# A change to a kernel

A Trainium2 kernel in raw Bass. Each change is traced through the code before it is run; then its result is given, and at the end why.

## The inputs

From the reference program:

~~~python
kernel_name = 'mk_gps_d2_gnn_r16_7c58ec'
~~~

The reference program's inputs, by name, type and shape:

~~~text
x: float32 [6250, 256]
src: int32 [100000]
dst: int32 [100000]
edge_weight: float32 [100000]
L0_gnn_w1: float32 [256, 256]
L0_gnn_gamma1: float32 [256]
L0_gnn_beta1: float32 [256]
L0_gnn_w2: float32 [256, 256]
L0_gnn_eps_weight: float32 [1]
L0_gnn_gamma_h: float32 [256]
L0_gnn_beta_h: float32 [256]
L0_mix_Wq: float32 [4, 256, 256]
L0_mix_Wk: float32 [4, 256, 256]
L0_mix_Wv: float32 [4, 256, 256]
L0_mix_Wo: float32 [4, 256, 256]
L0_mix_bo: float32 [4, 256]
L0_mix_ln1_g: float32 [4, 256]
L0_mix_ln1_b: float32 [4, 256]
L0_mix_W1: float32 [4, 256, 1024]
L0_mix_b1: float32 [4, 1024]
L0_mix_W2: float32 [4, 1024, 256]
L0_mix_b2: float32 [4, 256]
L0_mix_ln2_g: float32 [4, 256]
L0_mix_ln2_b: float32 [4, 256]
L0_ffn_router_w: float32 [8, 256]
L0_ffn_w1: float32 [8, 256, 256]
L0_ffn_b1: float32 [8, 256]
L0_ffn_w2: float32 [8, 256, 256]
L0_ffn_b2: float32 [8, 256]
L1_gnn_W_layer: float32 [256, 256]
L1_gnn_b_layer: float32 [256]
L1_gnn_w_a1: float32 [1, 256]
L1_gnn_b_a1: float32 [1]
L1_gnn_w_a2: float32 [1, 256]
L1_gnn_b_a2: float32 [1]
L1_mix_ln1_g: float32 [256]
L1_mix_ln1_b: float32 [256]
L1_mix_Wx: float32 [256, 256]
L1_mix_bx: float32 [256]
L1_mix_Wq: float32 [32, 4]
L1_mix_Wk: float32 [32, 4]
L1_mix_Wv: float32 [32, 32]
L1_mix_Wo: float32 [256, 256]
L1_mix_bo: float32 [256]
L1_mix_ln2_g: float32 [256]
L1_mix_ln2_b: float32 [256]
L1_mix_W1: float32 [256, 1024]
L1_mix_b1: float32 [1024]
L1_mix_W2: float32 [1024, 256]
L1_mix_b2: float32 [256]
L1_ffn_attention_mask: float32 [8, 1, 1, 256]
L1_ffn_wr: float32 [256, 1]
L1_ffn_br: float32 [1]
L1_ffn_w1: float32 [256, 1024]
L1_ffn_b1: float32 [1024]
L1_ffn_w2: float32 [1024, 256]
L1_ffn_b2: float32 [256]
~~~

## The kernel

This version passes the check below. Parts that the changes do not touch are left out, as marked.

~~~python
from contextlib import ExitStack, contextmanager
import numpy as np
import concourse.bass as bass
from concourse import mybir
F32 = mybir.dt.float32
I32 = mybir.dt.int32
BF16 = mybir.dt.bfloat16
ALU = mybir.AluOpType
ACT = mybir.ActivationFunctionType
AX_X = mybir.AxisListType.X
ds = bass.ds
P = 128
N = 6250
D = 256
# ... lines 15 to 18 left out
NCH = N // CW
# ... lines 20 to 29 left out
class Phase:
# ... lines 31 to 36 left out
    def sb(self, name, shape, dt=F32):
        return self.ctx.enter_context(self.nc.sbuf_tensor(f"{self.name}_{name}", shape, dt))
    def ps(self, name, shape, dt=F32):
        return self.ctx.enter_context(self.nc.psum_tensor(f"{self.name}_{name}", shape, dt))
    def sem(self, name):
        s = self.nc.alloc_semaphore(f"{self.name}_{name}")
        self.sems.append(s)
        return s
# ... lines 45 to 114 left out
HB = NODES // P
PB = 4
NB = 110
# ... lines 118 to 122 left out
class Edges:
    def __init__(self, nc, scratch, keep, sums, orders, table_d):
        def sb(ctx, name, shape, dt=F32):
            return ctx.enter_context(nc.sbuf_tensor(f"edges_{name}", shape, dt))
        self.nc, self.orders, self.table_d = nc, orders, table_d
        self.place = [None, sb(keep, "place1", [P, ET], I32)]
        self.record = [None, sb(keep, "record1", [P, ET, 3])]
        self.acc, self.bucket = sb(sums, "acc", [P, HB, D + 1]), sb(scratch, "bucket", [1, NPR], I32)
        self.rec, self.idx = sb(scratch, "rec", [P, ST, 3]), sb(scratch, "idx", [P, ST], I32)
        self.one = [sb(scratch, f"one{b}", [P, 2 * PB, P]) for b in range(2)]
# ... lines 133 to 140 left out
        sem = lambda name: nc.alloc_semaphore(f"edges_{name}")
# ... lines 142 to 144 left out
        self.landed = [sem(f"landed{q}") for q in range(GR)]
        self.scaled, self.onehot, self.summed, self.added = (sem(n) for n in ("scaled", "onehot", "summed", "added"))
    def dve_rank(self, dve, v):
        vec, mask, run = self.nc.vector, self.mask, self.run
        def select(v):
            if v >= 3:
                dve.wait_ge(self.picked, v - 2)
            vec.tensor_scalar(mask[v % 3][:, :], self.hi[:, :], float(v), None, ALU.is_equal).then_inc(self.masked, 1)
# ... lines 153 to 156 left out
        if v < HB:
# ... lines 158 to 160 left out
            vec.tensor_tensor_scan(run[v % 2][:, :], mask[v % 3][:, :], mask[v % 3][:, :], self.base[:, v:v + 1], ALU.add, ALU.bypass).then_inc(self.scanned, 1)
        if v:
# ... lines 163 to 165 left out
            vec.copy_predicated(self.pos[:, :], mask[(v - 1) % 3][:, :].bitcast(mybir.dt.uint16), run[(v - 1) % 2][:, :]).then_inc(self.picked, 1)
    def dve_place(self, dve):
        vec, rank_i = self.nc.vector, self.place[1]
        dve.wait_ge(self.picked, HB)
        vec.tensor_scalar(rank_i[:, :], self.pos[:, :], -1.0, None, ALU.add).then_inc(self.placed, 1)
        dve.wait_ge(self.placed, 1)
        vec.tensor_scalar(self.lane_i[:, :], rank_i[:, :], P - 1, None, ALU.bitwise_and).then_inc(self.placed, 1)
        vec.tensor_scalar(self.tile_i[:, :], rank_i[:, :], 7, None, ALU.logical_shift_right).then_inc(self.placed, 1)
        dve.wait_ge(self.placed, 3)
        vec.scalar_tensor_tensor(rank_i[:, :], self.lane_i[:, :], float(ST), self.tile_i[:, :], ALU.mult, ALU.add).then_inc(self.placed, 1)
# ... lines 176 to 203 left out
    def pool_prepare(self, pool):
# ... lines 205 to 211 left out
        nc.gpsimd.tensor_copy(self.idx[:, :], self.rec[:, :, 1]).then_inc(self.ready, 1)
        pool.wait_ge(self.ready, GR + 1)
    def pool_gather(self, pool, n):
        if n >= GR:
            pool.wait_ge(self.summed, (n - GR + 1) * PB)
        for j in range(2 * PB):
            t = n * 2 * PB + j
            self.nc.gpsimd.indirect_dma_start(self.g[n % GR][:, j, 0:D], None, self.table_d, bass.IndirectOffsetOnAxis(self.idx[:, t:t + 1], 0)).then_inc(
                self.landed[n % GR], 16)
    def dve_select(self, dve, n):
        if n == 0:
            dve.wait_ge(self.ready, GR + 1)
        if n >= 2:
            dve.wait_ge(self.summed, (n - 1) * PB)
        T8 = 2 * PB
        self.nc.vector.tensor_tensor(self.one[n % 2][:, :, :], self.iota_t[:, None, :].to_broadcast([P, T8, P]),
                                     self.rec[:, n * T8:(n + 1) * T8, 0:1].to_broadcast([P, T8, P]), ALU.is_equal).then_inc(self.onehot, 1)
    def dve_add(self, dve, u, s_ps):
        h = dve.value_load(self.bucket[0:1, u:u + 1], min_val=0, max_val=HB - 1)
        dve.wait_ge(self.summed, u + 1)
        if u:
            dve.wait_ge(self.added, u)
        self.nc.vector.tensor_tensor(self.acc[:, ds(h, 1), :], self.acc[:, ds(h, 1), :], s_ps[u % 2][:, None, 0:D + 1], ALU.add).then_inc(self.added, 1)
    def act_scale(self, act, n):
        if n == 0:
            act.wait_ge(self.ready, GR + 1)
        act.wait_ge(self.landed[n % GR], (n // GR + 1) * (32 * PB))
# ... lines 239 to 242 left out
    def pe_sum(self, pe, u, s_ps):
        n, k = u // PB, u % PB
        if k == 0:
            pe.wait_ge(self.onehot, n + 1)
            pe.wait_ge(self.scaled, n + 1)
        if u >= 2:
            pe.wait_ge(self.added, u - 1)
        for t in range(2):
            mm = self.nc.tensor.matmul(s_ps[u % 2][:, 0:D + 1], self.one[n % 2][:, 2 * k + t, :], self.g[n % GR][:, 2 * k + t, :], start=(t == 0), stop=(t == 1))
        mm.then_inc(self.summed, 1)
def open_stage(nc, name, x_d, table_d, keys, weights, orders, edges, c_d):
    S = range(2)
    with Phase(nc, name) as ph:
# ... lines 256 to 262 left out
        ident, eps_t = ph.sb("ident", [P, P]), ph.sb("eps", [P, 1])
# ... lines 264 to 281 left out
        split, counted, summed, laid = ([ph.sem(f"{n}{s}") for s in S] for n in ("split", "counted", "summed", "laid"))
        masked, scanned, picked, placed, signed = ph.sem("masked"), ph.sem("scanned"), ph.sem("picked"), ph.sem("placed"), ph.sem("signed")
# ... lines 284 to 287 left out
        def _(sp):
# ... lines 289 to 297 left out
            for c in range(NCH):
# ... lines 299 to 306 left out
                sp.dma_start(rows_of(table_d, c), row[c % 3][:, :, :]).then_inc(row_saved[c % 3], 16)
            for s in S:
                sp.wait_ge(laid[s], 10)
                sp.dma_start(orders[s][1].rearrange("(p j) -> p j", j=PB), bucket_i[s][0:NB, :]).then_inc(saved, 16)
# ... lines 311 to 315 left out
        def _(dve):
# ... lines 317 to 362 left out
            def counts(s):
                dve.wait_ge(signed, HB * (s + 1))
# ... lines 365 to 368 left out
            def lay_out(s):
                dve.wait_ge(summed[s], 1)
# ... lines 371 to 386 left out
                nc.vector.tensor_tensor(passed[s][:, :, :], cum[s][:, None, :].to_broadcast([P, PB, HB]),
                                        number[:, :].unsqueeze(2).to_broadcast([P, PB, HB]), ALU.is_le).then_inc(laid[s], 1)
                dve.wait_ge(laid[s], 7)
                nc.vector.tensor_reduce(in_bucket[s][:, :], passed[s][:, :, :], AX_X, ALU.add).then_inc(laid[s], 1)
# ... lines 391 to 428 left out
        def _(act):
            def root(c):
# ... lines 431 to 435 left out
                nc.scalar.activation(rstd[c % 2][:, :], dev[c % 2][:, :], ACT.Exp, scale=-0.5).then_inc(inverted, 1)
            def compare(s, v):
                n = HB * s + v
                if n >= 2:
                    act.wait_ge(signed, n - 1)
                nc.scalar.activation(signs[n % 2][:, :], hi[s][:, :], ACT.Sign, bias=half[:, v:v + 1], accum_out=above[s][:, v:v + 1]).then_inc(signed, 1)
# ... lines 442 to 455 left out
        def _(pe):
            pe.wait_ge(ident_in, 16)
            def total(s):
# ... lines 459 to 462 left out
                nc.tensor.matmul(sums[s][:, 64:64 + HB], ones[:, :], count[s][:, :], start=True, stop=True).then_inc(summed[s], 1)
# ... lines 464 to 477 left out
        def _(pool):
            nc.gpsimd.memset(edges.acc[:, :, :], 0.0).then_inc(cleared, 1)
# ... lines 480 to 491 left out
class RowNorm:
    def __init__(self, nc, ph, x, ident, turned_ps, gain, offset, eps=1e-5, by_exp=False, depth=2, read=None):
        self.depth, self.read = depth, read
        self.nc, self.x, self.ident, self.ps, self.gain, self.offset, self.by_exp, self.eps = nc, x, ident, turned_ps, gain, offset, by_exp, eps
# ... lines 496 to 516 left out
    def act_root(self, act, n, b):
# ... lines 518 to 525 left out
        self.nc.scalar.activation(self.rstd[b][:, :], self.dev[b][:, :], ACT.Exp, scale=-0.5).then_inc(self.inverted, 1)
    def dve_norm(self, dve, n, b):
# ... lines 528 to 533 left out
        if self.read is not None:
            dve.wait_ge(self.read, n + START - self.depth + 1)
# ... lines 536 to 555 left out
def attend_rows(nc, name, span, edges, first, x_d, qT_d, mixer, c_d, gain_d, offset_d, wq_d, wk_d, wv_d, wo_d, bo_d):
    KH, KP, R, scale = 2, P, 32, 32 ** -0.25
    NQ = D // R
    with SpanPhase(nc, name, span) as ph:
        x = [ph.sb(f"x{b}", [TT, 2, D]) for b in range(2)]
        ident, blocks, eighth, bo, diag = ph.sb("ident", [P, P]), ph.sb("blocks", [KP, KH, P]), ph.sb("eighth", [P, P]), ph.sb("bo", [P, 2]), ph.sb("diag", [P, 2, P])
# ... lines 562 to 565 left out
        kmax, run, nbias, fade, ksum = ([ph.sb(f"{n}{b}", [KP, KH]) for b in range(2)] for n in ("kmax", "run", "nbias", "fade", "ksum"))
# ... lines 567 to 573 left out
        s_ps = [ph.ps(f"s_ps{k}", [P, 512]) for k in range(2)]
# ... lines 575 to 591 left out
        def _(sp):
# ... lines 593 to 597 left out
            def save(c):
                sp.wait_ge(qT_copied, c + NOW)
                sp.dma_start(qT_d[:, :, ds(c * CW, CW)], qT[c % 2][:, :, :]).then_inc(q_saved[c % 2], 16)
# ... lines 601 to 679 left out
        def _(act):
# ... lines 681 to 686 left out
            for c in range(NCH):
# ... lines 688 to 697 left out
                last.then_inc(faded, 1)
# ... lines 699 to 702 left out
                nc.scalar.activation(qe[b][:], qs[b][:], ACT.Exp, scale=scale).then_inc(q_exp, 1)
# ... lines 704 to 726 left out
        def _(dve):
# ... lines 728 to 740 left out
            def added(c, k):
# ... lines 742 to 750 left out
            for c in range(NCH):
# ... lines 752 to 754 left out
                nc.vector.tensor_reduce(kmax[b][:, :], kps, AX_X, ALU.max).then_inc(k_maxed, 1)
                dve.wait_ge(k_maxed, c + NOW)
                dve.wait_ge(k_run, c + PREV)
                dve.wait_ge(faded, c + PREV)
# ... lines 759 to 761 left out
                nc.vector.tensor_scalar(nbias[b][:, :], run[b][:, :], -scale, None, ALU.mult).then_inc(k_bias, 1)
# ... lines 763 to 765 left out
                nc.vector.tensor_reduce(qmax[b][:, :], qps, AX_X, ALU.max).then_inc(q_maxed, 1)
# ... lines 767 to 777 left out
                nc.vector.tensor_reduce(qsum[b][:, :], qe[b][:], AX_X, ALU.add).then_inc(q_summed, 1)
# ... lines 779 to 785 left out
                dve.wait_ge(faded, c + NOW)
# ... lines 787 to 803 left out
def forward_rows(nc, name, span, edges, first, rank, KH, KP, x_d, qT_d, mixer, out_d, c_d, gain_d, offset_d, w1_d, b1_d, w2_d, b2_d):
    F = 4 * D
    FG = F // P
    with (SpanPhase(nc, name, span) if span else Phase(nc, name)) as ph:
# ... lines 808 to 813 left out
        ident, ones, diag, b2row = ph.sb("ident", [P, P]), ph.sb("ones", [P, TT]), ph.sb("diag", [P, 2, P]), ph.sb("b2row", [TT, D])
# ... lines 815 to 817 left out
        s_ps = [ph.ps(f"s_ps{k}", [P, 512]) for k in range(2)]
# ... lines 819 to 830 left out
        def _(sp):
            for b in range(2):
                sp.sem_inc(saved[b], 16)
            def load(c, b):
                sp.dma_start(q[b][:, :, :], qT_d[:, :, ds(c * CW, CW)]).then_inc(loaded[b], 16)
# ... lines 836 to 915 left out
        def _(dve):
# ... lines 917 to 927 left out
            def added(c, k):
# ... lines 929 to 964 left out
def attend_low(nc, name, span, x_d, qT_d, mixer, c_d, gain_d, offset_d, wx_d, bx_d, wq_d, wk_d, wv_d, wo_d, bo_d):
    KP, R, NQ = 32, 4, 8
    with SpanPhase(nc, name, span) as ph:
        x = [ph.sb(f"x{b}", [TT, 2, D]) for b in range(3)]
        ident, blocks, eighth, diag = ph.sb("ident", [P, P]), ph.sb("blocks", [KP, D]), ph.sb("eighth", [P, KP]), ph.sb("diag", [P, 2, P])
# ... lines 970 to 975 left out
        kmax, run, nbias, fade, ksum = ([ph.sb(f"{n}{b}", [KP, 1]) for b in range(2)] for n in ("kmax", "run", "nbias", "fade", "ksum"))
# ... lines 977 to 986 left out
        (k_made, q_made, ekT_made, sum_made, qT_made, k_maxed, k_run, k_bias, q_plus, q_maxed, q_less, q_exp, q_summed, q_rec, q_normed, k_exp, faded,
         ekT_copied, qT_copied, sum_added, total_added) = (ph.loop_sem(n) for n in (
             "k_made", "q_made", "ekT_made", "sum_made", "qT_made", "k_maxed", "k_run", "k_bias", "q_plus", "q_maxed", "q_less", "q_exp", "q_summed",
             "q_rec", "q_normed", "k_exp", "faded", "ekT_copied", "qT_copied", "sum_added", "total_added"))
        started, ended, turned, scaled, fed_made, fed_plus, ctx_made, masked, ctx_turned, ctx_copied, mixed, kept = (ph.sem(n) for n in (
            "started", "ended", "turned", "scaled", "fed_made", "fed_plus", "ctx_made", "masked", "ctx_turned", "ctx_copied", "mixed", "kept"))
        ln = RowNorm(nc, ph, x, ident, turn_ps, gain, offset, by_exp=True, depth=3, read=sum_made)
# ... lines 994 to 1000 left out
        def _(sp):
# ... lines 1002 to 1008 left out
            def save(c):
                sp.wait_ge(qT_copied, c + NOW)
                sp.dma_start(qT_d[:, :, ds(c * CW, CW)], qT[c % 2][:, :, :]).then_inc(q_saved[c % 2], 16)
# ... lines 1012 to 1096 left out
        def _(act):
# ... lines 1098 to 1108 left out
            for c in range(NCH):
# ... lines 1110 to 1113 left out
                nc.scalar.activation(ek[b][:, :], kps, ACT.Exp, bias=nbias[b][:, 0:1], accum_out=ksum[b][:, 0:1]).then_inc(k_exp, 1)
                act.wait_ge(sum_added, c + OLD)
                nc.scalar.activation(fade[b][:, :], run[1 - b][:, :], ACT.Exp, bias=nbias[b][:, 0:1]).then_inc(faded, 1)
# ... lines 1117 to 1120 left out
                nc.scalar.activation(qe[b][:], qs[b][:], ACT.Exp).then_inc(q_exp, 1)
# ... lines 1122 to 1134 left out
            for k in range(2):
                last = nc.scalar.activation(means[:, k, :], k_ps[:, k * P:k * P + KP], ACT.Identity, bias=offset[:, k:k + 1], scale=gain[:, k:k + 1])
# ... lines 1137 to 1147 left out
        def _(dve):
# ... lines 1149 to 1167 left out
            def sums_added(c, b):
                dve.wait_ge(sum_made, c + NOW)
                dve.wait_ge(sum_added, c + PREV)
                nc.vector.scalar_tensor_tensor(sumt[:, :], sumt[:, :], fade[b][:, 0:1], sums, ALU.mult, ALU.add).then_inc(sum_added, 1)
            dve.wait_ge(started, 7)
            dve.wait_ge(folded, 2)
            for c in range(NCH):
# ... lines 1175 to 1177 left out
                nc.vector.tensor_reduce(kmax[b][:, :], kps, AX_X, ALU.max).then_inc(k_maxed, 1)
                dve.wait_ge(k_maxed, c + NOW)
                dve.wait_ge(k_run, c + PREV)
                dve.wait_ge(faded, c + PREV)
# ... lines 1182 to 1190 left out
                nc.vector.tensor_reduce(qmax[b][:, :], qb[b][:], AX_X, ALU.max).then_inc(q_maxed, 1)
# ... lines 1192 to 1201 left out
                nc.vector.tensor_reduce(qsum[b][:, :], qe[b][:], AX_X, ALU.add).then_inc(q_summed, 1)
# ... lines 1203 to 1205 left out
                dve.wait_ge(faded, c + NOW)
                dve.wait_ge(total_added, c + PREV)
                nc.vector.scalar_tensor_tensor(total[:, :], total[:, :], fade[b][:, 0:1], ksum[b][:, :], ALU.mult, ALU.add).then_inc(total_added, 1)
# ... lines 1209 to 1223 left out
GR = 5
EARLY_ROWS = 13
def bucket_rows(nc, sp, order, rec, bucket, loaded):
    sp.dma_start(rec[:, 0:ST, :], order[0].rearrange("(p t) c -> p t c", p=P)).then_inc(loaded, 16)
# ... lines 1228 to 1234 stand in the diff
            return ctx.enter_context(nc.sbuf_tensor(f"messages_{name}", shape, dt))
        self.nc, self.order, self.table_d = nc, order, table_d
        self.acc, self.ident, self.bucket = sb("acc", [P, HB, D + 1], ctx=held), sb("ident", [P, P], ctx=held), sb("bucket", [1, NPR], I32)
# ... lines 1238 to 1244 stand in the diff
        self.heldT = [sb(f"heldT{b}", [P, T8, P], BF16) for b in range(2)]
        self.stays, self.a1_c, self.look = sb("stays", [P, NPR]), sb("a1_c", [P, NPR]), sb("look", [P, NPR, LOOK], BF16)
# ... lines 1247 to 1266 stand in the diff
        pool.dma_start(self.bucket[0:1, :], order[1].rearrange("(o u) -> o u", o=1)).then_inc(self.loaded, 16)
        pool.wait_ge(self.loaded, 32)
        nc.gpsimd.tensor_copy(self.idx[:, :], self.rec[:, :, 1]).then_inc(self.ready, 1)
# ... lines 1270 to 1281 stand in the diff
        if n == 0:
            dve.wait_ge(self.ready, 2)
        if n >= ONES:
# ... lines 1285 to 1301 stand in the diff
        vec, b = self.nc.vector, n % 2
        now, new = slice(n * PB, (n + 1) * PB), slice(n * PB + 1, (n + 1) * PB + 1)
        dve.wait_ge(self.peaked, 2 * n + 2)
        if n:
            dve.wait_ge(self.raw, n)
        vec.tensor_tensor_scan(self.best[:, new], self.stays[:, now], self.peak[b][:, :], self.best[:, n * PB:n * PB + 1], ALU.mult, ALU.max).then_inc(self.chained, 1)
# ... lines 1308 to 1310 left out
        vec.tensor_tensor(self.mraw[b][:, :], self.best[:, new], self.a1_c[:, now], ALU.add).then_inc(self.raw, 1)
# ... lines 1312 to 1314 left out
        vec.scalar_tensor_tensor(self.m32[b][:, :], self.mraw[b][:, :], 0.01, self.mraw[b][:, :], ALU.mult, ALU.max).then_inc(self.maxed, 1)
        dve.wait_ge(self.maxed, n + 1)
        vec.tensor_copy(self.look[:, now, 3], self.m32[b][:, :]).then_inc(self.m_hi, 1)
        dve.wait_ge(self.m_hi, n + 1)
        vec.tensor_tensor(self.look[:, now, 4], self.m32[b][:, :], self.look[:, now, 3], ALU.subtract).then_inc(self.m_mid, 1)
        dve.wait_ge(self.m_mid, n + 1)
        vec.tensor_tensor(self.m[:, new], self.look[:, now, 3], self.look[:, now, 4], ALU.add).then_inc(self.m_sum, 1)
# ... lines 1322 to 1324 left out
        vec.tensor_tensor(self.drop[b][:, :], self.m[:, now], self.m[:, new], ALU.subtract).then_inc(self.dropped, 1)
    def dve_exponents(self, dve, n):
# ... lines 1327 to 1340 stand in the diff
        if n >= 2:
            dve.wait_ge(self.exped, n - 1)
        vec.tensor_tensor(self.d[b][:, :], self.lz[b][:, :], self.found[b][:, :, 1], ALU.subtract).then_inc(self.less, 1)
    def dve_weight(self, dve, n):
        if not 0 <= n < NB:
            return
        one = self.one[n % ONES]
        dve.wait_ge(self.held_s, n + 1)
        dve.wait_ge(self.exped, n + 1)
        self.nc.vector.tensor_tensor(one[:, :, :], one[:, :, :], self.ev[n % 2][:, :].unsqueeze(2).to_broadcast([P, T8, P]), ALU.mult).then_inc(self.weighted, 1)
    def dve_add(self, dve, n, k):
        if not 0 <= n < NB:
            return
        u = n * PB + k
        h = dve.value_load(self.bucket[0:1, u:u + 1], min_val=0, max_val=HB - 1)
        if k == 0:
            dve.wait_ge(self.faded, n + 1)
# ... lines 1358 to 1364 stand in the diff
            return
        act.wait_ge(self.onehot, n + 1)
        act.wait_ge(self.shifted, n + 1)
        if n:
            act.wait_ge(self.hturned, 2 * n)
        for j in range(T8):
            ins = self.nc.scalar.activation(self.held[:, j, :], self.one[n % ONES][:, j, :], ACT.Copy, scale=self.a2s[n % 2][:, j:j + 1])
        ins.then_inc(self.held_s, 1)
    def act_sign(self, act, n, k):
        if not 0 <= n < NB:
            return
# ... lines 1376 to 1382 stand in the diff
        b = n % 2
        act.wait_ge(self.dropped, n + 1)
        if n >= 2:
# ... lines 1386 to 1394 stand in the diff
        act.wait_ge(self.less, n + 1)
        if n >= 2:
            act.wait_ge(self.weighted, n - 1)
        self.nc.scalar.activation(self.ev[n % 2][:, :], self.d[n % 2][:, :], ACT.Exp).then_inc(self.exped, 1)
    def pe_turn(self, pe, n, k):
        if not 0 <= n < NB:
# ... lines 1401 to 1417 stand in the diff
        mm.then_inc(self.looked, 1)
    def pe_sum(self, pe, n, k):
        if not 0 <= n < NB:
            return
        u = n * PB + k
# ... lines 1423 to 1430 stand in the diff
        ones = ph.sb("ones", [1, P])
        a1_rows, a2_rows, a1_t = ph.sb("a1_rows", [HB, P]), ph.sb("a2_rows", [NT, TT]), ph.sb("a1_t", [P, NPR])
        bucket_row, bucket_f, is_bucket = ph.sb("bucket_row", [P, NPR], I32), ph.sb("bucket_f", [P, NPR]), ph.sb("is_bucket", [HB, NPR])
        rest, low, least, number, spare = ph.sb("rest", [P, NPR]), ph.sb("low", [NT, 1]), ph.sb("least", [1, 1]), ph.sb("number", [P, 1]), ph.sb("spare", [P, P])
        p_ps, t_ps = ph.ps("p_ps", [P, 512]), ph.ps("t_ps", [P, 512])
        loaded, edge0, pre, found0 = (ph.sem(n) for n in ("loaded", "edge0", "pre", "found0"))
        ident, iota_t, look, shift, stays = ms.ident, ms.iota_t, ms.look, ms.shift, ms.stays
# ... lines 1438 to 1440 left out
        def _(sp):
            sp.wait_ge(edge0, 1)
            for to, src in ((iota_t[:, :], c_d["iota"]), (ident[:, :], c_d["ident"]), (a1_rows[0:HB - 1, :], scores_d[1, 0:FULL].rearrange("(h l) -> h l", l=P)),
                            (a1_rows[HB - 1:HB, 0:N - FULL], scores_d[1, FULL:N].rearrange("(o l) -> o l", o=1)),
                            (a2_rows[:, :], scores_d[0].rearrange("(t p) -> t p", p=TT)), (bucket_row[:, :], ms.order[1].partition_broadcast(P))):
# ... lines 1446 to 1460 left out
        def _(dve):
            nc.vector.memset(a1_rows[:, :], 0.0).then_inc(edge0, 1)
            nc.vector.memset(ones[:, :], 1.0).then_inc(edge0, 1)
            nc.vector.memset(ms.best[:, 0:1], 0.0).then_inc(edge0, 1)
            nc.vector.memset(ms.m[:, 0:1], 0.0).then_inc(edge0, 1)
            nc.vector.memset(stays[:, 0:1], 0.0).then_inc(edge0, 1)
            nc.vector.memset(look[:, :, 5:6], 0.0).then_inc(edge0, 1)
            nc.vector.memset(ms.acc[:, :, :], 0.0).then_inc(edge0, 1)
# ... lines 1469 to 1472 left out
            step(nc.vector.tensor_reduce(low[:, :], a2_rows[:, :], AX_X, ALU.min))
            dve.wait_ge(found0, 1)
            step(nc.vector.tensor_reduce(least[:, :], p_ps[0:1, 0:NT], AX_X, ALU.min))
            step(nc.vector.tensor_tensor_reduce(spare[:, :], ident[:, :], iota_t[:, :], 1.0, 0.0, ALU.mult, ALU.add, number[:, :]))
            dve.wait_ge(found0, 2)
            step(nc.vector.tensor_scalar(shift[:, 0:1], p_ps[:, 64:65], -1.0, 1.0, ALU.mult, ALU.add))
            step(nc.vector.tensor_scalar(shift[:, 1:2], p_ps[:, 64:65], -1.0, None, ALU.add))
# ... lines 1480 to 1485 left out
            step(nc.vector.tensor_scalar(ms.a1_c[:, :], a1_t[:, :], shift[:, 1:2], None, ALU.add))
            step(nc.vector.tensor_copy(look[:, :, 0], a1_t[:, :]))
            dve.wait_ge(pre, 11)
            step(nc.vector.tensor_tensor(rest[:, :], a1_t[:, :], look[:, :, 0], ALU.subtract))
            dve.wait_ge(pre, 12)
            step(nc.vector.tensor_copy(look[:, :, 1], rest[:, :]))
            dve.wait_ge(pre, 13)
            step(nc.vector.tensor_tensor(look[:, :, 2], rest[:, :], look[:, :, 1], ALU.subtract))
            dve.wait_ge(pre, 14)
            dve.wait_ge(edge0, 7)
def forward_messages(nc, name, span, ms, KH, KP, x_d, qT_d, mixer, out_d, c_d, gain_d, offset_d, w1_d, b1_d, w2_d, b2_d):
    F = 4 * D
    FG = F // P
    STEPS = 4
    with SpanPhase(nc, name, span) as ph:
# ... lines 1501 to 1505 left out
        ident, ones, diag, b2row = ms.ident, ph.sb("ones", [P, TT]), ph.sb("diag", [P, 2, P]), ph.sb("b2row", [TT, D])
        gain, offset, b2, b1 = ph.sb("gain", [P, 2]), ph.sb("offset", [P, 2]), ph.sb("b2", [P, 2]), ph.sb("b1", [P, FG])
        w1, w2 = ph.sb("w1", [P, 2, F]), ph.sb("w2", [P, FG, D])
        a_ps, y_ps = ph.ps("a_ps", [P, 512]), ph.ps("y_ps", [P, 512])
        f_ps = [ph.ps(f"f_ps{i}", [P, 512]) for i in range(2)]
        ms.banks(ph)
# ... lines 1512 to 1522 left out
        def _(sp):
            def load(c, b):
                sp.dma_start(q[b][:, :, :], qT_d[:, :, ds(c * CW, CW)]).then_inc(loaded[b], 16)
# ... lines 1526 to 1539 left out
        def _(pe):
# ... lines 1541 to 1546 left out
                    for k in range(KH):
                        mm = nc.tensor.matmul(aps[:, t, :], q[b][:, k, t * TT:(t + 1) * TT], mixer[0:KP, k, :], start=(k == 0), stop=(k == KH - 1))
                mm.then_inc(a_made, 1)
# ... lines 1550 to 1562 stand in the diff
                mm = nc.tensor.matmul(y_ps[0:TT, k * P:(k + 1) * P], ones[:, :], diag[:, k, :], start=True, stop=True)
            mm.then_inc(b2_made, 1)
            pe.wait_ge(weights, 16 * len(loads))
# ... lines 1566 to 1568 left out
            for c in range(NCH):
                b, s = c % 2, STEPS * c - 2
# ... lines 1571 to 1596 left out
                step(s + 2, next_attention, lambda: lower_part(0, 0))
                step(s + 3, lambda: lower_part(0, 1), lambda: lower_part(1, 0))
                if c + 1 < NCH:
# ... lines 1600 to 1606 stand in the diff
            act.preload_act_table_set("natural_log_exp_and_others")
            act.wait_ge(ln.eps_ready, 1)
            act.wait_ge(weights, 16 * len(loads))
            ln.act_root(act, 0, 0)
            ln.act_affine(act, 0, 0, up_done)
            def step(s, first, second, reload=False):
                ms.act_sign(act, s + 1, 0)
                first()
                ms.act_sign(act, s + 1, 1)
                ms.act_held(act, s + 2)
# ... lines 1617 to 1619 left out
                ms.act_fade(act, s + 1)
                ms.act_exp(act, s)
            for c in range(NCH):
                b, s = c % 2, STEPS * c - 2
# ... lines 1624 to 1635 left out
                        ln.act_affine(act, c + 1, 1 - b, up_done)
                step(s, lambda: curve(0), lambda: curve(1), reload=True)
                step(s + 1, lambda: curve(2), lambda: curve(3), reload=True)
# ... lines 1639 to 1645 stand in the diff
            def attention(c, b):
                dve.wait_ge(loaded[b], c // 2 * 32 + 32)
                dve.wait_ge(a_made, c + NOW)
# ... lines 1649 to 1656 left out
                    dve.wait_ge(saved[b], c // 2 * 16)
                nc.vector.tensor_tensor(y[b][:, :, :], x[b][:, :, :], b2row[:, None, :].to_broadcast([TT, 2, D]), ALU.add).then_inc(b2_added, 1)
            def step(s, first, second):
# ... lines 1660 to 1674 stand in the diff
            dve.wait_ge(weights, 16 * len(loads))
            for k in range(2):
                nc.vector.tensor_scalar(diag[:, k, :], ident[:, :], b2[:, k:k + 1], None, ALU.mult).then_inc(prep, 1)
# ... lines 1678 to 1682 left out
            for c in range(NCH):
                b, s = c % 2, STEPS * c - 2
# ... lines 1685 to 1699 left out
                    nc.vector.tensor_tensor(y[c % 2][:, :, :], yps, y[c % 2][:, :, :], ALU.add).then_inc(y_added, 1)
                step(s, last_output, lambda: None)
                step(s + 1, lambda: None, lambda: None)
# ... lines 1703 to 1709 stand in the diff
    def __init__(self, ph, x_d, xn_d, mix_d, c_d, router_d, w1_d, w2_d, b1_d, b2_d):
        NE, E2 = 8, self.SHOWN
        self.x = [ph.sb(f"x{b}", [P, 2, CW]) for b in range(3)]
        self.xn, self.mix = ([ph.sb(f"{n}{b}", [TT, 2, D]) for b in range(3)] for n in ("xn", "mix"))
        self.ident, self.router, self.before = ph.sb("ident", [P, P]), ph.sb("router", [P, 2, NE]), ph.sb("before", [TT, NE, NE])
# ... lines 1715 to 1731 left out
def message_layer(nc, name, ahead, edges, xn_d, u_d, norm_d, factors, c_d, eps_d, w1_d, w2_d, g1_d, o1_d, g2_d, o2_d, spread):
# ... lines 1733 to 1742 left out
    with Phase(nc, name) as ph:
        acc = edges.acc
        ident, w1, w2, epsw, eps_t = ph.sb("ident", [P, P]), ph.sb("w1", [P, 2, D]), ph.sb("w2", [P, 2, D]), ph.sb("epsw", [P, 1]), ph.sb("eps", [P, 1])
# ... lines 1746 to 1753 left out
        o_ps, m_ps = ([ph.ps(f"{n}{b}", [P, 512]) for b in range(3)] for n in ("o_ps", "m_ps"))
        d_ps = ph.ps("d_ps", [P, 512])
# ... lines 1756 to 1828 left out
        def _(act):
# ... lines 1830 to 1851 left out
            for c in range(NCH):
                after(act, u_made, c - 2)
                for h in range(2):
                    ins = nc.scalar.activation(y[c % 3][:, h, 0:CW], z[:, h, c * CW:(c + 1) * CW], ACT.Relu, bias=shift1[:, h:h + 1], scale=scale1[:, h:h + 1])
# ... lines 1856 to 1858 left out
        def _(dve):
            def join(g):
# ... lines 1861 to 1863 left out
                nc.vector.scalar_tensor_tensor(yr[g % 3][0:lanes, 0:tiles, :], xn[g % 3][0:lanes, 0:tiles, :], epsw[0:lanes, 0:1],
                                               acc[0:lanes, 2 * g:2 * g + tiles, 0:D], ALU.mult, ALU.add).then_inc(joined, 1)
# ... lines 1866 to 1869 left out
            def factors_of(k, statted, gain, offset, scale, shift):
# ... lines 1871 to 1878 left out
                nc.vector.tensor_tensor(scale, inv[:, :], gain[:, :], ALU.mult).then_inc(sem, 1)
                dve.wait_ge(sem, 3)
                nc.vector.tensor_tensor(t[:, :], mv[:, :, 0], scale, ALU.mult).then_inc(sem, 1)
                dve.wait_ge(sem, 4)
                nc.vector.tensor_tensor(shift, offset[:, :], t[:, :], ALU.subtract).then_inc(sem, 1)
                dve.wait_ge(sem, 5)
            nc.vector.memset(eps_t[:, :], 1e-5).then_inc(eps_set, 1)
            nc.vector.tensor_scalar(deg[:, :], acc[:, :, D], 1.0, None, ALU.max).then_inc(counted, 1)
# ... lines 1887 to 1905 left out
def experts_project(nc, name, ahead, u_d, factors, x2_d, rows_d, table_d, w1_d, w2_d, w_d, b_d, wa_d, ba_d, a_d, edges, spread):
# ... lines 1907 to 1913 left out
    with Phase(nc, name) as ph:
# ... lines 1915 to 1917 left out
        ident, router, before, b1, b2 = ahead.ident, ahead.router, ahead.before, ahead.b1, ahead.b2
# ... lines 1919 to 1925 left out
        acc = [ph.sb(f"acc{b}", [TT, 2, D]) for b in range(4)]
# ... lines 1927 to 1939 left out
        turn_ps, l_ps, r_ps = ph.ps("turn_ps", [P, 512]), ph.ps("l_ps", [P, 512]), ph.ps("r_ps", [P, 512])
        f_ps, y_ps = [ph.ps(f"f_ps{b}", [P, 512]) for b in range(3)], [ph.ps(f"y_ps{b}", [P, 512]) for b in range(2)]
# ... lines 1942 to 1952 left out
        statted1, aggred1, rooted1, inverted1, normed1, n1_turned, n1_copied, made, added, scored = (ph.sem(n) for n in (
            "statted1", "aggred1", "rooted1", "inverted1", "normed1", "n1_turned", "n1_copied", "made", "added", "scored"))
# ... lines 1955 to 1967 left out
        def _(sp):
# ... lines 1969 to 1981 left out
            for c in range(NCH + 2):
                if 3 <= c + 3 < NCH:
                    load(c + 3)
                if 0 <= c - 2 < NCH:
                    sp.wait_ge(added, 2 * (c - 2) + 2)
                    sp.dma_start(rows_of(table_d, c - 2), row[c % 2][:, :, 0:D + 2]).then_inc(h_saved[c % 2], 16)
# ... lines 1988 to 1990 left out
                if c < NCH:
                    sp.wait_ge(y_read, SLOTS_OF * (c + 1))
                    sp.dma_start(rows_of(x2_d, c), acc[c % 4][:, :, :]).then_inc(x2_saved[c % 4], 16)
# ... lines 1994 to 2003 left out
        def _(pe):
# ... lines 2005 to 2056 left out
            def fall(n):
# ... lines 2058 to 2109 left out
        def _(act):
# ... lines 2111 to 2118 left out
            def roots(c0, c1, c2):
# ... lines 2120 to 2125 left out
                if c1 is not None:
                    act.wait_ge(less, c1 + 1)
                    after(act, comb_ready, c1 - 1)
                    nc.scalar.activation(ex[c1 % 2][:, :, :], les[c1 % 2][:, :, :], ACT.Exp).then_inc(exped, 1)
                if c0 is not None:
                    act.wait_ge(rooted0, c0 + 1)
                    after(act, t_made, c0 - 1)
                    nc.scalar.activation(rstd0[c0 % 2][:, :], dev0[c0 % 2][:, :], ACT.Exp, scale=-0.5).then_inc(inverted0, 1)
                if c2 is not None:
                    act.wait_ge(rooted1, c2 + 1)
                    after(act, normed1, c2 - 1)
                    nc.scalar.activation(rstd1[c2 % 2][:, :], dev1[c2 % 2][:, :], ACT.Exp, scale=-0.5).then_inc(inverted1, 1)
# ... lines 2138 to 2185 left out
        def _(dve):
# ... lines 2187 to 2211 left out
            def rows0(c):
# ... lines 2213 to 2222 left out
                nc.vector.tensor_tensor(acc[c % 4][:, :, :], x1[c % 2][:, :, :], t[c % 2][:, :, :], ALU.add).then_inc(t_made, 1)
# ... lines 2224 to 2255 left out
            def begin(c):
# ... lines 2257 to 2259 left out
                nc.vector.tensor_tensor(acc[c % 4][:, :, :], acc[c % 4][:, :, :], yps[m % 2], ALU.add).then_inc(y_read, 1)
# ... lines 2261 to 2287 left out
            def plus_bias(c, j):
# ... lines 2289 to 2292 left out
                nc.vector.tensor_tensor(row[c % 2][:, j, :], r_ps[0:TT, 0:WE], bias[:, :], ALU.add).then_inc(added, 1)
                if j == 1:
                    dve.wait_ge(added, 2 * c + 2)
# ... lines 2296 to 2351 left out
def close_tokens(nc, name, ms, out_d, mix_d, add_d, c_d, wr_d, br_d, w1_d, b1_d, w2_d, b2_d):
# ... lines 2353 to 2366 left out
    with Phase(nc, name) as ph:
        acc, ident = ms.acc, ms.ident
# ... lines 2369 to 2377 left out
        dev, rstd, plus, shift, wraw = (ph.sb(n, [P, HB]) for n in ("dev", "rstd", "plus", "shift", "wraw"))
# ... lines 2379 to 2387 left out
        rooted, inverted, shifted = (ph.sem(n) for n in ("rooted", "inverted", "shifted"))
# ... lines 2389 to 2423 left out
        def _(pe):
# ... lines 2425 to 2445 left out
            def fall(c, j, half):
# ... lines 2447 to 2507 left out
        def _(act):
# ... lines 2509 to 2514 left out
            def rows_made(c):
# ... lines 2516 to 2519 left out
                act.wait_ge(shifted, group + 1)
# ... lines 2521 to 2584 left out
        def _(dve):
            def scale(n):
# ... lines 2587 to 2628 left out
            def invert(k):
# ... lines 2630 to 2634 left out
                nc.vector.scalar_tensor_tensor(shift[:, a:e], mv[:, a:e, 0], -1.0, rstd[:, a:e], ALU.mult, ALU.mult).then_inc(shifted, 1)
# ... lines 2636 to 2710 left out
            nc.vector.tensor_scalar(floor[:, :], acc[:, :, D], 1e-30, None, ALU.max).then_inc(spread, 1)
# ... lines 2712 to 2737 left out
def network(nc, a, out_d, parts=None):
# ... lines 2739 to 2744 left out
    orders = [[dram(f"sorted_{n}", [SLOTS, 3]), nc.dram_tensor(f"bucket_{n}", [NPR], I32).ap()] for n in ("dst", "src")]
# ... lines 2746 to 2756 left out
    with nc.Block() as block:
        span = Span(nc, "mixer", block)
        @block.gpsimd
        def _(pool):
            edges.pool_spread_first(pool)
            edges.pool_prepare(pool)
            for n in range(NB):
                edges.pool_gather(pool, n)
                if n in behind:
                    pool.wait_ge(edges.landed[n % GR], 16 * 2 * PB * (n // GR + 1))
# ... lines 2767 to 2789 left out
    held, later = ExitStack(), ExitStack()
    ms = Messages(nc, held, later, orders[1], h_rows)
# ... lines 2792 to 2871 left out
~~~

## The check

Each version is built for the chip and then run in the instruction-level simulator with its race detector on. The run must end, and the outputs must be finite and agree with the reference within bounds. A version can fail by a data race, a semaphore race, a deadlock, NaN or inf, wrong values, a read of memory that it has not written, or a refusal by the build. The simulator fills memory that was never written with NaN and refuses most reads of bytes that still belong to an earlier tile.

## Change 1, to the kernel above

~~~diff
--- before.py
+++ after.py
@@ -1228,7 +1228,11 @@
     sp.dma_start(bucket[0:1, :], order[1].rearrange("(o u) -> o u", o=1)).then_inc(loaded, 16)
 LOOK = 6
 T8 = 2 * PB
-HELD, ONES = 1, 4
+ONES = 5
+ROWS = 6
+LAG = 2
+FADES = 4
+LOOK_AT = 288
 class Messages:
     def __init__(self, nc, held, ctx, order, table_d):
         def sb(name, shape, dt=F32, ctx=ctx):
@@ -1238,7 +1242,7 @@
         self.lane, self.idx = sb("lane", [P, ST]), sb("idx", [P, ST], I32)
         with ExitStack() as early:
             self.rec = sb("rec", [P, ST, 3], ctx=early)
-        self.g = [sb(f"g{q}", [P, T8, D + 2]) for q in range(GR)]
+        self.g = [sb(f"g{q}", [P, T8, D + 2]) for q in range(ROWS)]
         self.iota_t = sb("iota", [P, P])
         self.one = [sb(f"one{b}", [P, T8, P]) for b in range(ONES)]
         self.held = sb("held", [P, T8, P])
@@ -1247,20 +1251,21 @@
         self.best, self.m, self.shift = sb("best", [P, NPR + 1]), sb("m", [P, NPR + 1]), sb("shift", [P, 2])
         self.a2s, self.peak, self.mraw, self.m32, self.drop, self.fall = ([sb(f"{n}{b}", [P, w]) for b in range(2)] for n, w in (
             ("a2s", T8), ("peak", PB), ("mraw", PB), ("m32", PB), ("drop", PB), ("fall", PB)))
-        self.fade = [sb(f"fade{b}", [P, PB]) for b in range(3)]
+        self.fade = [sb(f"fade{b}", [P, PB]) for b in range(FADES)]
         self.found, self.z, self.lz, self.d, self.ev = ([sb(f"{n}{b}", s) for b in range(2)] for n, s in (
             ("found", [P, T8, 2]), ("z", [P, T8]), ("lz", [P, T8]), ("d", [P, T8]), ("ev", [P, T8])))
         sem = lambda name: nc.alloc_semaphore(f"messages_{name}")
         self.loaded, self.ready = sem("loaded"), sem("ready")
-        self.landed = [sem(f"landed{q}") for q in range(GR)]
+        self.landed = [sem(f"landed{q}") for q in range(ROWS)]
         (self.onehot, self.shifted, self.held_s, self.hturned, self.signed, self.peaked, self.chained, self.raw, self.maxed, self.m_hi, self.m_mid,
          self.m_sum, self.dropped, self.fallen, self.faded, self.looked, self.read, self.zs, self.lzs, self.less, self.exped, self.weighted, self.summed,
          self.added) = (sem(n) for n in (
              "onehot", "shifted", "held_s", "hturned", "signed", "peaked", "chained", "raw", "maxed", "m_hi", "m_mid",
              "m_sum", "dropped", "fallen", "faded", "looked", "read", "zs", "lzs", "less", "exped", "weighted", "summed", "added"))
     def banks(self, ph):
-        self.hT_ps, self.look_ps = ph.ps("hT_ps", [P, 512]), ph.ps("look_ps", [P, 512])
+        self.hT_ps = [ph.ps(f"hT_ps{k}", [P, 512]) for k in range(2)]
         self.s_ps = [ph.ps(f"s_ps{k}", [P, 512]) for k in range(2)]
+        self.look_ps = self.s_ps[0][:, LOOK_AT:LOOK_AT + T8 * LOOK]
     def pool_prepare(self, pool):
         nc, order = self.nc, self.order
         pool.dma_start(self.rec[:, :, :], order[0].rearrange("(p t) c -> p t c", p=P)).then_inc(self.loaded, 16)
@@ -1270,12 +1275,12 @@
         nc.gpsimd.tensor_copy(self.lane[:, :], self.rec[:, :, 0]).then_inc(self.ready, 1)
         pool.wait_ge(self.ready, 2)
     def pool_gather(self, pool, n):
-        if n >= GR:
-            pool.wait_ge(self.summed, (n - GR + 1) * PB)
+        if n >= ROWS:
+            pool.wait_ge(self.summed, (n - ROWS + 1) * PB)
         for j in range(T8):
             t = n * T8 + j
-            self.nc.gpsimd.indirect_dma_start(self.g[n % GR][:, j, :], None, self.table_d, bass.IndirectOffsetOnAxis(self.idx[:, t:t + 1], 0)).then_inc(
-                self.landed[n % GR], 16)
+            self.nc.gpsimd.indirect_dma_start(self.g[n % ROWS][:, j, :], None, self.table_d, bass.IndirectOffsetOnAxis(self.idx[:, t:t + 1], 0)).then_inc(
+                self.landed[n % ROWS], 16)
     def dve_hold(self, dve, n):
         if not 0 <= n < NB:
             return
@@ -1285,17 +1290,17 @@
             dve.wait_ge(self.summed, (n - ONES + 1) * PB)
         self.nc.vector.tensor_tensor(self.one[n % ONES][:, :, :], self.iota_t[:, None, :].to_broadcast([P, T8, P]),
                                      self.lane[:, n * T8:(n + 1) * T8].unsqueeze(2).to_broadcast([P, T8, P]), ALU.is_equal).then_inc(self.onehot, 1)
-        dve.wait_ge(self.landed[n % GR], (n // GR + 1) * (16 * T8))
+        dve.wait_ge(self.landed[n % ROWS], (n // ROWS + 1) * (16 * T8))
         if n >= 2:
             dve.wait_ge(self.held_s, n - 1)
-        self.nc.vector.tensor_scalar(self.a2s[n % 2][:, :], self.g[n % GR][:, :, D + 1], self.shift[:, 0:1], 1.0, ALU.add, ALU.max).then_inc(self.shifted, 1)
+        self.nc.vector.tensor_scalar(self.a2s[n % 2][:, :], self.g[n % ROWS][:, :, D + 1], self.shift[:, 0:1], 1.0, ALU.add, ALU.max).then_inc(self.shifted, 1)
     def dve_peak(self, dve, n, k):
         if not 0 <= n < NB:
             return
         if n >= 2:
             dve.wait_ge(self.chained, n - 1)
         dve.wait_ge(self.signed, 2 * n + k + 1)
-        self.nc.vector.tensor_reduce(self.peak[n % 2][:, 2 * k:2 * k + 2], self.hT_ps[:, :].rearrange("p (u e) -> p u e", u=2), AX_X, ALU.max).then_inc(self.peaked, 1)
+        self.nc.vector.tensor_reduce(self.peak[n % 2][:, 2 * k:2 * k + 2], self.hT_ps[k][:, :].rearrange("p (u e) -> p u e", u=2), AX_X, ALU.max).then_inc(self.peaked, 1)
     def dve_chain(self, dve, n):
         if not 0 <= n < NB:
             return
@@ -1327,14 +1332,17 @@
         if not 0 <= n < NB:
             return
         vec, b = self.nc.vector, n % 2
-        dve.wait_ge(self.looked, n + 1)
+        if n >= LAG:
+            dve.wait_ge(self.summed, (n - LAG) * PB + 3)
+        else:
+            dve.wait_ge(self.looked, n + 1)
         if n >= 2:
             dve.wait_ge(self.less, n - 1)
-        vec.tensor_reduce(self.found[b][:, :, :], self.look_ps[:, 0:T8 * LOOK].rearrange("p (j k c) -> p j k c", k=2, c=3), AX_X, ALU.add).then_inc(self.read, 1)
+        vec.tensor_reduce(self.found[b][:, :, :], self.look_ps.rearrange("p (j k c) -> p j k c", k=2, c=3), AX_X, ALU.add).then_inc(self.read, 1)
         dve.wait_ge(self.read, n + 1)
         if n >= 2:
             dve.wait_ge(self.lzs, n - 1)
-        vec.tensor_tensor(self.z[b][:, :], self.found[b][:, :, 0], self.g[n % GR][:, :, D + 1], ALU.add).then_inc(self.zs, 1)
+        vec.tensor_tensor(self.z[b][:, :], self.found[b][:, :, 0], self.g[n % ROWS][:, :, D + 1], ALU.add).then_inc(self.zs, 1)
         dve.wait_ge(self.zs, n + 1)
         vec.scalar_tensor_tensor(self.lz[b][:, :], self.z[b][:, :], 0.01, self.z[b][:, :], ALU.mult, ALU.max).then_inc(self.lzs, 1)
         dve.wait_ge(self.lzs, n + 1)
@@ -1358,7 +1366,7 @@
         dve.wait_ge(self.summed, u + 1)
         if u:
             dve.wait_ge(self.added, u)
-        self.nc.vector.scalar_tensor_tensor(self.acc[:, ds(h, 1), :], self.acc[:, ds(h, 1), :], self.fade[n % 3][:, k:k + 1], self.s_ps[u % 2][:, None, 0:D + 1],
+        self.nc.vector.scalar_tensor_tensor(self.acc[:, ds(h, 1), :], self.acc[:, ds(h, 1), :], self.fade[n % FADES][:, k:k + 1], self.s_ps[u % 2][:, None, 0:D + 1],
                                             ALU.mult, ALU.add).then_inc(self.added, 1)
     def act_held(self, act, n):
         if not 0 <= n < NB:
@@ -1376,7 +1384,7 @@
         if n >= 2:
             act.wait_ge(self.looked, n - 1)
         act.wait_ge(self.hturned, 2 * n + k + 1)
-        self.nc.scalar.activation(self.heldT[n % 2][:, k * PB:(k + 1) * PB, :], self.hT_ps[:, :].rearrange("p (j e) -> p j e", j=PB), ACT.Sign).then_inc(self.signed, 1)
+        self.nc.scalar.activation(self.heldT[n % 2][:, k * PB:(k + 1) * PB, :], self.hT_ps[k][:, :].rearrange("p (j e) -> p j e", j=PB), ACT.Sign).then_inc(self.signed, 1)
     def act_fade(self, act, n):
         if not 0 <= n < NB:
             return
@@ -1386,9 +1394,9 @@
             act.wait_ge(self.faded, n - 1)
         self.nc.scalar.activation(self.fall[b][:, :], self.drop[b][:, :], ACT.Relu, scale=-1.0).then_inc(self.fallen, 1)
         act.wait_ge(self.fallen, n + 1)
-        if n >= 3:
-            act.wait_ge(self.added, (n - 2) * PB)
-        self.nc.scalar.activation(self.fade[n % 3][:, :], self.fall[b][:, :], ACT.Exp, scale=-1.0).then_inc(self.faded, 1)
+        if n >= FADES:
+            act.wait_ge(self.added, (n - FADES + 1) * PB)
+        self.nc.scalar.activation(self.fade[n % FADES][:, :], self.fall[b][:, :], ACT.Exp, scale=-1.0).then_inc(self.faded, 1)
     def act_exp(self, act, n):
         if not 0 <= n < NB:
             return
@@ -1401,17 +1409,19 @@
             return
         if k == 0:
             pe.wait_ge(self.held_s, n + 1)
-        if n or k:
-            pe.wait_ge(self.peaked, 2 * n + k)
+        if n:
+            pe.wait_ge(self.peaked, 2 * n + k - 1)
         for j in range(PB):
-            mm = self.nc.tensor.transpose(self.hT_ps[:, j * P:(j + 1) * P], self.held[:, k * PB + j, :], self.ident[:, :])
+            mm = self.nc.tensor.transpose(self.hT_ps[k][:, j * P:(j + 1) * P], self.held[:, k * PB + j, :], self.ident[:, :])
         mm.then_inc(self.hturned, 1)
     def pe_look(self, pe, n):
         if not 0 <= n < NB:
             return
         pe.wait_ge(self.m_mid, n + 1)
         pe.wait_ge(self.signed, 2 * n + 2)
-        if n:
+        if n >= LAG:
+            pe.wait_ge(self.added, (n - LAG) * PB + 1)
+        elif n:
             pe.wait_ge(self.read, n)
         for j in range(T8):
             mm = self.nc.tensor.matmul(self.look_ps[:, j * LOOK:(j + 1) * LOOK], self.heldT[n % 2][:, j, :], self.look[:, n * PB + j // 2, :], start=True, stop=True)
@@ -1423,8 +1433,10 @@
         pe.wait_ge(self.weighted, n + 1)
         if u >= 2:
             pe.wait_ge(self.added, u - 1)
+        if u == 0:
+            pe.wait_ge(self.read, LAG)
         for t in range(2):
-            mm = self.nc.tensor.matmul(self.s_ps[u % 2][:, 0:D + 1], self.one[n % ONES][:, 2 * k + t, :], self.g[n % GR][:, 2 * k + t, 0:D + 1], start=(t == 0), stop=(t == 1))
+            mm = self.nc.tensor.matmul(self.s_ps[u % 2][:, 0:D + 1], self.one[n % ONES][:, 2 * k + t, :], self.g[n % ROWS][:, 2 * k + t, 0:D + 1], start=(t == 0), stop=(t == 1))
         mm.then_inc(self.summed, 1)
 def prepare_messages(nc, name, span, ms, scores_d, c_d):
     with SpanPhase(nc, name, span) as ph:
@@ -1550,13 +1562,13 @@
             def step(s, first, second):
                 ms.pe_turn(pe, s + 1, 0)
                 first()
-                ms.pe_sum(pe, s - 1, 0)
-                ms.pe_sum(pe, s - 1, 1)
+                ms.pe_sum(pe, s - LAG, 0)
+                ms.pe_sum(pe, s - LAG, 1)
                 ms.pe_turn(pe, s + 1, 1)
                 second()
                 ms.pe_look(pe, s)
-                ms.pe_sum(pe, s - 1, 2)
-                ms.pe_sum(pe, s - 1, 3)
+                ms.pe_sum(pe, s - LAG, 2)
+                ms.pe_sum(pe, s - LAG, 3)
             attention(0, 0)
             pe.wait_ge(prep, 3)
             for k in range(2):
@@ -1600,7 +1612,7 @@
                     pe.wait_ge(a_added, c + 1 + NOW)
                     ln.pe_turn(pe, c + 1, 1 - b)
                 lower_part(1, 1)
-            for s in range(STEPS * NCH - 2, NB + 1):
+            for s in range(STEPS * NCH - 2, NB + LAG):
                 step(s, lambda: None, lambda: None)
         @block.scalar
         def _(act):
@@ -1639,7 +1651,7 @@
                 step(s + 2, lambda: None, root)
                 step(s + 3, lambda: None, lambda: None)
                 affine()
-            for s in range(STEPS * NCH - 2, NB + 1):
+            for s in range(STEPS * NCH - 2, NB + LAG):
                 step(s, lambda: None, lambda: None)
         @block.vector
         def _(dve):
@@ -1660,15 +1672,15 @@
                 ms.dve_hold(dve, s + 2)
                 ms.dve_peak(dve, s + 1, 0)
                 first()
-                ms.dve_add(dve, s - 1, 0)
-                ms.dve_add(dve, s - 1, 1)
+                ms.dve_add(dve, s - LAG, 0)
+                ms.dve_add(dve, s - LAG, 1)
                 ms.dve_peak(dve, s + 1, 1)
                 ms.dve_chain(dve, s + 1)
                 second()
                 ms.dve_exponents(dve, s)
-                ms.dve_add(dve, s - 1, 2)
+                ms.dve_add(dve, s - LAG, 2)
                 ms.dve_weight(dve, s)
-                ms.dve_add(dve, s - 1, 3)
+                ms.dve_add(dve, s - LAG, 3)
             ln.dve_start(dve)
             nc.vector.memset(ones[:, :], 1.0).then_inc(prep, 1)
             attention(0, 0)
@@ -1703,7 +1715,7 @@
                 step(s + 2, next_rows, lambda: None)
                 step(s + 3, next_norm, next_bias)
             finish(NCH - 1)
-            for s in range(STEPS * NCH - 2, NB + 1):
+            for s in range(STEPS * NCH - 2, NB + LAG):
                 step(s, lambda: None, lambda: None)
 class Ahead:
     SHOWN = 2
~~~

### Trace

1. The hunks in order.
 - Constants: HELD goes; ONES 4→5; ROWS=6, LAG=2, FADES=4 and LOOK_AT=288 are new.
 - `g` goes from 5 to 6 buffers, `one` from 4 to 5, `fade` from 3 to 4, `landed` from 5 to 6.
 - `banks`: `hT_ps` becomes two banks; `look_ps` becomes columns 288..335 of `s_ps[0]`.
 - `pool_gather`, `dve_hold`, `dve_exponents`: modulo ROWS.
 - `dve_peak`, `act_sign`, `pe_turn`: `hT_ps[k]`, with the `peaked` wait one lower.
 - `dve_exponents`, `pe_look`, `pe_sum`: new waits on `summed`, `added`, `read`.
 - `act_fade`, `dve_add`: modulo FADES.
 - Steps on PE and DVE: sums and adds move from block s-1 to s-2; three tails run to NB+LAG.

2. PSUM count. Before: hT, look and two s banks, 4 in all. After: two hT and two s, again 4, beside a_ps, y_ps and two f_ps. That is 8 banks, as before. Sums use columns 0..256 and look uses 288..335, disjoint and inside 512. The AP holds 48 columns, split as 8 by 2 by 3, which matches `rearrange` with k=2, c=3.

3. Can a start flag in the shared bank damage a sum? The Trainium skill's PSUM page says `first_mm` clears bits over the whole bank but keeps data. PE order at step s is sum(s-2,0), sum(s-2,1), turn, look(s), sum(s-2,2), sum(s-2,3). Both matmuls of each sum pair are adjacent, so no look matmul falls inside an open group. Sum(s-2,2) clears bits over the finished look columns, but their data stay readable. Nothing accumulates there later, since every look matmul has start=True.

4. Can PE write bank 0 while DVE reads it? Take s=10.
 - Sum(8,0) is u=32 and waits `added` >= 31, which is add(7,2).
 - look(10) waits `added` >= 8*4+1 = 33, which is add(8,0), so that read of bank 0 is over. DVE may be in add(8,1), on bank 1.
 - Sum(8,2), u=34, waits `added` >= 33 and writes bank 0. exponents(10) waits `summed` >= 8*4+3 = 35, the completion of exactly that sum. Of the sums, only sum(8,3), bank 1, can then run.
 - The next bank 0 writer is sum(9,0), u=36, waiting `added` >= 35. Increment 35 is add(8,2), which DVE issues after exponents(10) and its `dve.wait_ge(self.read, n + 1)`. The look read is complete.

5. Is look(10) complete when exponents(10) reads, given that the `looked` wait is gone for n >= 2? Increment 35 of `summed` comes from a later matmul on PE, and the Trainium skill's TensorE page says matmuls complete in program order. The data are there.

6. First trips. Sums start at s=2. look(0) has no wait and a fresh bank. look(1) waits `read` >= 1. exponents(0) and (1) wait `looked` 1 and 2, and no sum runs yet. Sum(0,0) waits `read` >= LAG = 2, both early reads. look(2) waits `added` >= 1, which follows through sum(0,0). exponents(2) waits `summed` >= 3, which is sum(0,2).

7. Do those waits form a cycle? DVE order is hold(s+2), peak(s+1,0), add(s-2,0), add(s-2,1), peak(s+1,1), chain(s+1), exponents(s), add(s-2,2), weight(s), add(s-2,3). Sum(s-2,2) needs add(s-2,0), earlier in DVE's queue. Sum(s-2,3) needs `added` 4(s-2)+2, add(s-2,1), also earlier. look(s) needs chain(s) and sign(s,1), both from step s-1. The `first`/`second` callbacks keep their place: exponents(s) already waited for look(s), which stands after PE's `second`. No cycle appears.

8. `hT_ps`. turn(n,k) waits `peaked` >= 2n+k-1. Peak(n-1,k) is increment 2(n-1)+k+1, the same number. Peak itself waited for `signed` 2n+k+1 of its own block, so ACT has also left the bank. For n=0 each bank is fresh. ACT reading bank 0 beside PE writing bank 1 is no collision. The `held` rewrite still waits `hturned` >= 2n, so removing the PE stall exposes nothing there.

9. `one` with 5 slots. hold(s+2)=n waits `summed` >= 4(n-4) = 4(s-2), all of block s-3, which is n-5, the slot's old owner. PE ran it in step s-1, so this neither races nor blocks. Weight and held reads of that slot preceded its sums.

10. `g` with 6 slots. Gather n waits `summed` >= 4(n-5), block n-6 complete, which covers exponents' read of column D+1 too. `landed[n%6]` reaches 128 per round: gather 6 gives 256 on slot 0, and hold(6) waits (6//6+1)*128 = 256. The eight DMAs are awaited at their full sum, and a new round starts only after sums that followed that wait. `rec` lies under early `g` buffers as before, and `ready` >= 2 closes its reads.

11. `fade` with 4 slots. At step s fade(s+1) is written while add(s-2) reads: 4 live blocks. fade(n) waits `added` >= 4(n-3), block n-4 complete. That was added in step s-1, so ACT is not stuck.

12. Tail. NB=110, so s ends at 111. Sum(109,3) and add(109,3) run there, u=439. exponents(109) waits `summed` >= 431, which sum(107,2) supplies. All three engines have the new limit, and out-of-range blocks return early.

13. Space. SBUF grows by 8*258*4 = 8256, plus 4096, plus 16: 12368 bytes per partition. The message buffers then come to roughly 151 KB. The tensors of `forward_messages` are partly left out, so the total cannot be formed. No printed use of HELD remains. Callers of `pool_gather` for messages are left out; its own waits do not depend on them.

14. Weighing. The riskiest new access is the DVE read of `look_ps` in the sum bank. `summed` (n-2)*4+3 closes it on one side, and `added` u-1 of the next even sum on the other. No race, cycle or unwritten read was found. The unsummed SBUF total is the main residual doubt. The forecast is a pass.

Verdict before the run: it passes the check (chance of passing: 80 in 100).

### Result

The version passed the check. It also gave the right result on a Trainium2 chip.

## Why change 1 passed

A near version failed with a data race:

~~~text
PsumBankConflict: PSUM bank conflict (core 0): Activation READ(forward1_hT_ps0) and the earlier DVE READ(forward1_hT_ps0) both use PSUM bank 4, partitions 0-31, and nothing orders them: the earlier instruction is DVE instruction #5940 and engine Activation is only synchronized with DVE instructions through #5937.
Prior Instruction I-67711 : DVE TensorReduce wait:S[messages_hturned]>=1 out=[dt.float32@messages_peak0_set:[[4, 128], [1, 2]]] in=[dt.float32@forward1_hT_ps0_set:[[512, 128], [256, 2], [1, 256]]] op=AluOpType.max axis=AxisListType.X  update:S[messages_peaked]++1
[cut]
~~~

From that version to this one (the hunks that bear on the fault; 4 others are left out):

~~~diff
--- before.py
+++ after.py
@@ -1300,5 +1300,5 @@
         if n >= 2:
             dve.wait_ge(self.chained, n - 1)
-        dve.wait_ge(self.hturned, 2 * n + k + 1)
+        dve.wait_ge(self.signed, 2 * n + k + 1)
         self.nc.vector.tensor_reduce(self.peak[n % 2][:, 2 * k:2 * k + 2], self.hT_ps[k][:, :].rearrange("p (u e) -> p u e", u=2), AX_X, ALU.max).then_inc(self.peaked, 1)
     def dve_chain(self, dve, n):
@@ -1409,5 +1412,4 @@
         if n:
             pe.wait_ge(self.peaked, 2 * n + k - 1)
-            pe.wait_ge(self.signed, 2 * n + k - 1)
         for j in range(PB):
             mm = self.nc.tensor.transpose(self.hT_ps[k][:, j * P:(j + 1) * P], self.held[:, k * PB + j, :], self.ident[:, :])
~~~

The easiest break was the `hT_ps[k]` bank, which PE writes and both ACT and DVE read. In the passing version `dve_peak` waits `self.signed, 2 * n + k + 1`, so DVE reads the bank only after ACT's Sign of the same block and half has finished. `pe_turn` then needs only `self.peaked, 2 * n + k - 1`, because peak (n-1, k) already implies that Sign.

The near version waited on `self.hturned, 2 * n + k + 1` instead. The message shows it: the DVE TensorReduce with `wait:S[messages_hturned]>=1` and the ACT read of `forward1_hT_ps0` share bank 4 with nothing between them. Two reads are enough. The rule is in the message and in the Trainium skill's PSUM page, which counts reads against reads of two engines in one bank and quadrant as a collision. The extra `signed` wait in the near `pe_turn` ordered PE against ACT, not DVE against ACT.

The second risk is `look_ps` inside `s_ps[0]`. The code closes it with `self.added, (n - LAG) * PB + 1` before the look matmuls and `self.summed, (n - LAG) * PB + 3` before DVE's read. The near run stopped earlier, so what happens without those waits is not run.

The trace in hindsight. The forecast was right. Step 8 decided it: peak waits for `signed` 2n+k+1. It used that for the turn's reuse of the bank and named only ACT against PE as collision; the ACT and DVE read pair was not stated, though the same line closes it. Steps 4 and 5 close the shared look bank.

Step 11's "`added` >= 4(n-3), block n-4 complete. That was added in step s-1" holds: with n=s+1 the block is s-3, added in step s-1. Step 6's "look(0) has no wait" is true only of the bank: `pe_look` for n=0 still waits on `m_mid` >= 1 and `signed` >= 2. Step 12's 431 recounts as (109-2)*4+3 = 431.

Step 13 rested on left-out lines; the result settles the space doubt, as the build accepted it.

To carry over. When a wait is moved on a PSUM bank that ACT and DVE both read, check that the two reads are ordered with each other, as well as with PE's next write.
